# Group-normalized dynamic pointwise convolution with attentions, batch norm and residual add

A Trainium2 kernel in raw Bass, and a series of changes to it. Each change is traced through the code, then its result is given.

The kernel takes images in pairs, one pair per turn, and cuts each image into seven column chunks that live in a ring of 14 SBUF slots. Sync loads and stores chunks. The scalar engine normalizes chunk f into `xn[:, f % 2]`, rounds it to a high part and evacuates products; the vector engine computes statistics, attentions, low parts, the mixed weight and the residual adds. The tensor engine accumulates high and low products in seven PSUM banks, while gpsimd prepares the folded batch-norm constants and adds the residual of the first image by accumulating DMA. Only explicit semaphores order the engines; several of them start from a preset count so that one formula per turn serves every wait.

## The inputs

The reference program's inputs, by name, type and shape:

~~~text
x: float32 [32, 512, 56, 56]
L0_conv_fc_w: float32 [32, 512]
L0_conv_abn_g: float32 [32]
L0_conv_abn_b: float32 [32]
L0_conv_abn_m: float32 [32]
L0_conv_abn_v: float32 [32]
L0_conv_ch_w: float32 [512, 32]
L0_conv_ch_b: float32 [512]
L0_conv_fl_w: float32 [512, 32]
L0_conv_fl_b: float32 [512]
L0_conv_kn_w: float32 [4, 32]
L0_conv_kn_b: float32 [4]
L0_conv_weight: float32 [4, 512, 512]
L0_conv_bn_g: float32 [512]
L0_conv_bn_b: float32 [512]
L0_conv_bn_m: float32 [512]
L0_conv_bn_v: float32 [512]
~~~

## The kernel

This version passes the check below. Parts that the changes do not touch are left out, as marked.

~~~python
import concourse.bass as bass
from concourse import mybir
from contextlib import ExitStack
P = 128
GROUP = 16
HIDDEN = 32
KERNELS = 4
CHUNKS = 7
RING = 2 * CHUNKS
BANKS = 7
X_SCALE = 256.0
W_TOP = 2.0 ** 15
GN_EPS = 1e-5
BN_EPS = 1e-5
def columns(ct):
    sizes = [("fc", ct * HIDDEN), ("heads", (2 * ct + KERNELS) * (HIDDEN + 1)),
             ("bn_v", ct), ("abn_v", HIDDEN), ("abn_g", HIDDEN), ("abn_b", HIDDEN), ("abn_m", HIDDEN),
             ("bn_g", ct), ("bn_b", ct), ("bn_m", ct), ("ident", P)]
    at, where = 0, {}
    for name, n in sizes:
        where[name] = (at, at + n)
        at += n
    return where, at
class Turn:
    def __init__(self, engine, i):
        self.engine, self.i, self.known = engine, i, {}
    def at(self, per_turn, c):
        if isinstance(self.i, int):
            return self.i * per_turn + c
        if per_turn not in self.known:
            self.known[per_turn] = self.engine.snap(self.i * per_turn)
        return self.known[per_turn] + c
def build(nc, x, wt, par, out):
    f32, f16 = mybir.dt.float32, mybir.dt.float16
    ALU, ACT, AX = mybir.AluOpType, mybir.ActivationFunctionType, mybir.AxisListType
    B, C, HW = x.shape
    CT = C // P
    COLS = HW // CHUNKS
    TURNS = B // 2
    HEADS = 2 * CT + KERNELS
# ... lines 41 to 44 left out
    with ctx:
        def sb(name, shape, dt=f32):
            return ctx.enter_context(nc.sbuf_tensor(name, shape, dt))
        def sem(name):
            return ctx.enter_context(nc.semaphore(name))
# ... lines 50 to 54 left out
        w = sb("weight", [P, CT, KERNELS, CT, P])
        mix = sb("mixed_weight", [P, CT, CT, P])
        whi = sb("w_hi", [P, 2, CT, CT, P], f16)
        wlo = sb("w_lo", [P, 2, CT, CT, P], f16)
# ... lines 59 to 61 left out
        SQ = 32
# ... lines 63 to 71 left out
        ve = sb("var_eps", [P, CT])
        ln = sb("ln_var", [P, CT])
        r0 = sb("rstd_guess", [P, CT])
        tmp = sb("newton", [P, CT])
        rstd = sb("rstd", [P, CT])
        nscale = sb("norm_scale", [P, 2, CT])
        nbias = sb("norm_bias", [P, 2, CT])
        pooled = sb("pooled", [P, CT])
        fcp = sb("fc_pooled", [P, CT, HIDDEN])
        fcs = sb("fc_sums", [P, HIDDEN])
        hid = sb("hidden", [P, HIDDEN + 1])
        prod = sb("head_products", [P, HEADS, HIDDEN + 1])
        fca = sb("fc_scaled", [P, CT, HIDDEN])
        hbias = sb("hidden_bias", [P, HIDDEN])
        z = sb("logits", [P, HEADS])
        kmax = sb("kernel_max", [P, 1])
        ez = sb("exp_logits", [P, HEADS])
        sig = sb("sigmoids", [P, 2 * CT])
        ksum = sb("kernel_sum", [P, 1])
        katt = sb("kernel_att", [P, KERNELS])
        catt = sb("channel_att_scaled", [P, CT])
        oscale = sb("out_scale", [P, 2, CT])
# ... lines 94 to 107 left out
        acc = [ctx.enter_context(nc.psum_tensor(f"product_{k}", [P, 512], f32)) for k in range(BANKS)]
        small = ctx.enter_context(nc.psum_tensor("small", [P, 512], f32))
        hid_p = small[:, 256:256 + HIDDEN]
        top_row, top_all = small[0:1, 64:64 + P], small[:, 200:201]
        BLOCK_W = KERNELS * CT * P
# ... lines 113 to 117 left out
        def by_block(tile):
            return tile[:, :, :, :].rearrange("p o t c -> p o (t c)")
        def p_(name):
            return pa[:, where[name][0]:where[name][1]]
        def ring(slot):
            u, n = divmod(slot, CHUNKS)
            return xs[:, u, :, n * COLS:(n + 1) * COLS]
# ... lines 125 to 134 left out
        oscale_ready = sem("oscale_ready")
        first_w_ready = sem("first_w_ready")
        wtop_ready = sem("wtop_ready")
        const_ready = sem("const_ready")
        means_ready = sem("means_ready")
        mv_clear = sem("mv_clear")
        var_ready = sem("var_ready")
        norm_ready = sem("norm_ready")
        pooled_ready = sem("pooled_ready")
        logits_ready = sem("logits_ready")
# ... lines 145 to 149 left out
        add_done = sem("add_done")
        ln_ready = sem("ln_ready")
        guess_ready = sem("guess_ready")
        exp_ready = sem("exp_ready")
        mix0_ready = sem("mix0_ready")
        whi_ready = sem("whi_ready")
        abs_done = sem("abs_done")
        first_whi_ready = sem("first_whi_ready")
        xn_ready = sem("xn_ready")
        hi_ready = sem("hi_ready")
        evac_done = sem("evac_done")
        bn_order = sem("bn_order")
        bn_vars_ready = sem("bn_vars_ready")
        bn_guess_ready = sem("bn_guess_ready")
        bn_ready = sem("bn_ready")
        fca_ready = sem("fca_ready")
        xn0_ready = sem("xn0_ready")
        first_hi_ready = sem("first_hi_ready")
        first_mix0_ready = sem("first_mix0_ready")
        residual_in = sem("residual_in")
        tail_biased = sem("tail_biased")
# ... lines 171 to 176 left out
        NORM_AHEAD, SPLIT_AHEAD = 2, 1
        EARLY_ADDS = CHUNKS
        PIECES = [(0, 0, 1), (0, 1, 3), (0, 3, 5), (0, 5, 7), (1, 0, 2), (1, 2, 4), (1, 4, 6), (1, 6, 7),
                  (2, 0, 1), (2, 1, 3), (2, 3, 5), (2, 5, 7), (3, 0, 2), (3, 2, 4), (3, 4, 6), (3, 6, 7)]
        @block.sync
        def _(sp):
            def load(b, slot):
                n = slot % CHUNKS
                sp.dma_start(ring(slot), x_d[b, :, :, n * COLS:(n + 1) * COLS]).then_inc(chunk_in[slot], 16)
            for j, (t, n, end) in enumerate(PIECES):
                cols = slice(n * COLS, end * COLS)
                sp.dma_start(xs[:, 0, t, cols], x_d[0, :, t, cols]).then_inc(piece_in[j], 16)
            sp.dma_start(pa[:, :], par).then_inc(params_in, 16)
            for o in range(CT):
                sp.dma_start(w[:, o], wt[:, o]).then_inc(weight_in[o], 16)
            for slot in range(CHUNKS, RING):
                load(1, slot)
            def refill(s):
                if s < 2:
                    sp.wait_ge(first_hi_ready, CT * (s + 1))
                if s == 0:
                    sp.wait_ge(xn0_ready, CT)
                else:
                    sp.wait_ge(xn_ready, s + 1)
                load(2, s)
            def product_alone(s):
                sp.wait_ge(evac_done, BANKS + CT * (s + 1))
                sp.dma_start(out_d[0, :, :, s * COLS:(s + 1) * COLS], y[:, s % 2]).then_inc(chunk_out[s], 16)
            def first_half():
                refill(0)
                refill(1)
                refill(2)
# ... lines 209 to 214 left out
            def body(i, last, first=False):
                turn = Turn(sp, i)
                if first:
                    first_half()
                for s in range(EARLY_ADDS if first else 0, RING - 1 if last else RING):
                    n = s % CHUNKS
                    b = 2 * i + s // CHUNKS
                    sp.wait_ge(add_done, turn.at(2 * RING, 4 + 2 * (s + 1)))
                    sp.dma_start(out_d[b, :, :, n * COLS:(n + 1) * COLS], ring(s)).then_inc(chunk_out[s], 16)
                    if not last:
                        sp.wait_ge(chunk_out[s], turn.at(16, 16))
                        load(b + 2, s)
            body(0, False, True)
# ... lines 228 to 230 left out
            for t in range(CT):
                sp.wait_ge(tail_done[t], 1)
                sp.dma_start(out_d[B - 1, :, t, (CHUNKS - 1) * COLS:], ring(RING - 1)[:, t]).then_inc(tail_out[t], 16)
            for s in range(RING):
                sp.wait_ge(chunk_out[s], 16 * (TURNS if s < RING - 1 else TURNS - 1))
            for t in range(CT):
                sp.wait_ge(tail_out[t], 16)
        @block.scalar
        def _(act):
            def norm(turn, f, t, fresh=False):
                u = f // CHUNKS % 2
                if t == 0:
                    act.wait_ge(norm_ready, turn.at(2, f // CHUNKS + 1))
                    if not fresh:
                        act.wait_ge(lo_ready, turn.at(RING, f - 1))
                ins = nc.scalar.activation(xn[:, f % 2, t], ring(f % RING)[:, t], ACT.Identity,
                                           bias=nbias[:, u, t:t + 1], scale=nscale[:, u, t:t + 1])
                if t == CT - 1:
                    ins.then_inc(xn_ready, 1)
            def split(turn, f):
                act.wait_ge(xn_ready, turn.at(RING, f + 1))
                nc.scalar.activation(xhi[:, f % 2], xn[:, f % 2], ACT.Copy).then_inc(hi_ready, 1)
            def evacuate(turn, s, t, first):
                k = 4 * s + t
# ... lines 255 to 263 left out
            def guess(turn, b):
                act.wait_ge(var_ready, turn.at(2, b + 1))
                nc.scalar.activation(ln[:, :], ve[:, :], ACT.Ln).then_inc(ln_ready, 1)
                act.wait_ge(ln_ready, turn.at(2, b + 2))
                nc.scalar.activation(r0[:, :], ln[:, :], ACT.Exp, scale=-0.5).then_inc(guess_ready, 1)
            def exponentials(turn, b):
                act.wait_ge(logits_ready, turn.at(2, b + 1))
                nc.scalar.activation(ez[:, :], z[:, :], ACT.Exp, scale=-1.0).then_inc(exp_ready, 1)
            def first_mix(turn, b):
                act.wait_ge(att_ready, turn.at(2, b + 1))
                if b or not isinstance(turn.i, int):
                    act.wait_ge(wlo_ready, turn.at(2, b))
                nc.scalar.activation(by_block(mix), w[:, :, 0].rearrange("p o t c -> p o (t c)"), ACT.Copy,
                                     scale=katt[:, 0:1]).then_inc(mix0_ready, 1)
            def split_weight(turn, b):
                act.wait_ge(mix_ready, turn.at(2, b))
                for t in range(CT):
                    nc.scalar.activation(whi[:, b % 2, :, t], mix[:, :, t], ACT.Copy,
                                         scale=catt[:, t:t + 1]).then_inc(whi_ready, 1)
            def top(o):
                act.wait_ge(weight_in[o], 16)
                if o:
                    act.wait_ge(abs_done, o)
                nc.scalar.activation(xn_free, w[:, o].rearrange("p k t c -> p (k t c)"), ACT.Abs,
                                     accum_out=wsum[:, o:o + 1]).then_inc(abs_done, 1)
            def first_hi(s, t):
                if s == 0 and t == 0:
                    act.wait_ge(norm_ready, 1)
                nc.scalar.activation(xhi0[:, t] if s == 0 else xhi[:, 1, t], ring(s)[:, t], ACT.Identity,
                                     bias=nbias[:, 0, t:t + 1], scale=nscale[:, 0, t:t + 1]).then_inc(first_hi_ready, 1)
            def mix_first(o):
                if o == 1:
                    act.wait_ge(att_ready, 1)
                nc.scalar.activation(mix[:, o], w[:, o, 0], ACT.Copy,
                                     scale=katt[:, 0:1]).then_inc(first_mix0_ready, 1)
            def weight_hi(o):
                if o == 0:
                    act.wait_ge(catt_ready, 1)
                act.wait_ge(first_mix_ready, o + 1)
                for t in range(CT):
                    nc.scalar.activation(whi[:, 0, o, t], mix[:, o, t], ACT.Copy,
                                         scale=catt[:, t:t + 1]).then_inc(first_whi_ready, 1)
            act.preload_act_table_set("natural_log_exp_and_others")
            act.sem_inc(evac_done, BANKS)
            act.sem_inc(ln_ready, 1)
            act.sem_inc(guess_ready, 1)
            act.sem_inc(whi_ready, CT)
            act.sem_inc(mix0_ready, 1)
            act.sem_inc(xn_ready, 1)
            act.sem_inc(hi_ready, 2)
            start = Turn(act, 0)
            act.wait_ge(bn_vars_ready, 1)
            nc.scalar.activation(ln_all[:, :], v_all[:, :], ACT.Ln).then_inc(bn_guess_ready, 1)
            act.wait_ge(bn_guess_ready, 1)
            nc.scalar.activation(r_all[:, :], ln_all[:, :], ACT.Exp, scale=-0.5).then_inc(bn_guess_ready, 1)
            guess(start, 0)
            top(0)
            top(1)
            exponentials(start, 0)
            top(2)
            mix_first(1)
            first_hi(0, 0)
            top(3)
            mix_first(2)
            first_hi(0, 1)
            first_hi(0, 2)
            first_hi(0, 3)
            weight_hi(0)
            weight_hi(1)
            for t in range(CT):
                first_hi(1, t)
            mix_first(3)
            weight_hi(2)
            weight_hi(3)
            act.wait_ge(abs_done, CT)
            for t in range(CT):
                norm(start, 1, t, True)
            for t in range(CT):
                norm(start, 2, t, True)
            split(start, 2)
            act.wait_ge(oscale_ready, 1)
            def body(i, last, first=False):
                turn = Turn(act, i)
                early = {"guess": (3, 3), "exp": (4, 2), "mix": (4, 2), "split": (5, 3)}
                usual = {"guess": (3, 0), "exp": (4, 0), "mix": (4, 1), "split": (5, 2)}
                for s in range(RING):
                    n, b = s % CHUNKS, s // CHUNKS + 1
                    prepare = not (last and b == 2)
                    at = early if first and b == 1 else usual
                    for t in range(CT):
                        if t == 0 and not (first and s < 2) and not (last and s + SPLIT_AHEAD >= RING):
                            split(turn, s + SPLIT_AHEAD)
                        if not (last and s == RING - 1):
                            evacuate(turn, s, t, first)
                        if last and s == RING - 2:
                            nc.scalar.activation(ring(s + 1)[:, t], ring(s + 1)[:, t], ACT.Identity,
                                                 bias=obias[:, t:t + 1]).then_inc(tail_biased, 1)
                        if not (first and s == 0) and not (last and s + NORM_AHEAD >= RING):
                            norm(turn, s + NORM_AHEAD, t)
                        if prepare:
                            if (n, t) == at["guess"]:
                                guess(turn, b)
                            if (n, t) == at["exp"]:
                                exponentials(turn, b)
                            if (n, t) == at["mix"]:
                                first_mix(turn, b)
                            if (n, t) == at["split"]:
                                split_weight(turn, b)
# ... lines 372 to 376 left out
        def _(dve):
            done = [0]
            def step(ins):
                done[0] += 1
                ins.then_inc(order, 1)
            def after(turn, younger=0):
                dve.wait_ge(order, turn.at(2 * STEPS, done[0] - younger))
            STEPS = 28 + CT
            def stats(turn, f, t):
                if t == 0:
                    loads_before = f // RING + (1 if f % RING >= CHUNKS else 0)
                    dve.wait_ge(chunk_in[f % RING], turn.at(16, 16 * loads_before))
                ins = nc.vector.bn_stats(bst[:, f // CHUNKS % 2, t, f % CHUNKS], ring(f % RING)[:, t])
                if t == CT - 1:
                    ins.then_inc(stats_done, 1)
            def piece_stats(j):
                t, n, end = PIECES[j]
                dve.wait_ge(piece_in[j], 16)
                for n in range(n, end):
                    ins = nc.vector.bn_stats(bst[:, 0, t, n], ring(n)[:, t])
                    if t == CT - 1:
                        ins.then_inc(stats_done, 1)
                    elif n == CHUNKS - 1:
                        ins.then_inc(tile_stats, 1)
                if end < CHUNKS:
                    return
# ... lines 403 to 409 left out
                if t == CT - 1:
                    ins.then_inc(means_ready, 1)
            def split(turn, f):
                dve.wait_ge(hi_ready, turn.at(RING, f + 1))
                nc.vector.tensor_tensor(xlo[:, f % 2], xn[:, f % 2], xhi[:, f % 2], ALU.subtract).then_inc(lo_ready, 1)
            def add(turn, s, half):
                dve.wait_ge(evac_done, turn.at(4 * RING, BANKS + 4 * s + 2 * half + 2))
                two = slice(2 * half, 2 * half + 2)
                nc.vector.tensor_tensor(ring(s)[:, two], ring(s)[:, two], y[:, s % 2, two], ALU.add).then_inc(add_done, 1)
            def newton(turn, r, guess_, v, t):
                step(nc.vector.tensor_tensor(t, guess_, guess_, ALU.mult))
                after(turn)
                step(nc.vector.tensor_tensor(t, t, v, ALU.mult))
                after(turn)
                step(nc.vector.tensor_scalar(t, t, -0.5, 1.5, ALU.mult, ALU.add))
                after(turn)
                step(nc.vector.tensor_tensor(r, guess_, t, ALU.mult))
                after(turn)
            def stats_complete(turn, b):
                dve.wait_ge(stats_done, turn.at(RING, CHUNKS * (b + 1)))
            def channel_means(turn, b):
                for t in range(CT):
                    ins = nc.vector.bn_aggr(mv[:, t], bst[:, b % 2, t].rearrange("p c k -> p (c k)"))
                ins.then_inc(means_ready, 1)
            def halves(tile):
                return tile.rearrange("p (g c) -> p g c", c=GROUP)
            def group_mean(turn, b):
                dve.wait_ge(means_ready, turn.at(2, b + 1))
                step(nc.vector.transpose(turned[:, :], mv[:, :, :].rearrange("p t k -> p (t k)")))
                after(turn)
                step(nc.vector.reduce_sum(group_sum[:, 0], halves(turned[:, :]), AX.X))
                after(turn)
                step(nc.vector.tensor_scalar(back[:, 0], group_sum[:, 0].unsqueeze(2).to_broadcast([P, SQ // GROUP, GROUP]),
                                             1.0 / GROUP, None, ALU.mult))
                after(turn)
            def group_var(turn, b):
# ... lines 446 to 457 left out
                nc.vector.scalar_tensor_tensor(out=ve[:, :], in0=grouped[:, 0, 0:CT, 1], scalar=GN_EPS,
                                               in1=grouped[:, 1, 0:CT, 0], op0=ALU.add,
                                               op1=ALU.add).then_inc(var_ready, 1)
                step(nc.vector.tensor_tensor(dev[:, :], mv[:, 0:CT, 0], grouped[:, 0, 0:CT, 0], ALU.subtract))
                step(nc.vector.tensor_copy(gm[:, :], grouped[:, 0, 0:CT, 0]))
            def norms(turn, b):
                u = b % 2
                dve.wait_ge(guess_ready, turn.at(2, b + 2))
                newton(turn, rstd[:, :], r0[:, :], ve[:, :], tmp[:, :])
                step(nc.vector.tensor_tensor(pooled[:, :], dev[:, :], rstd[:, :], ALU.mult))
                step(nc.vector.tensor_scalar(nscale[:, u], rstd[:, :], X_SCALE, None, ALU.mult))
                after(turn, 1)
                step(nc.vector.tensor_tensor(fcp[:, :, :], fca[:, :, :],
                                             pooled[:, :].unsqueeze(2).to_broadcast([P, CT, HIDDEN]), ALU.mult))
                after(turn)
                nc.vector.tensor_reduce(fcs[:, :], fcp[:, :, :].rearrange("p t a -> p a t"), AX.X,
                                        ALU.add).then_inc(pooled_ready, 1)
                nc.vector.scalar_tensor_tensor(out=nbias[:, u], in0=gm[:, :], scalar=-1.0, in1=nscale[:, u],
                                               op0=ALU.mult, op1=ALU.mult).then_inc(norm_ready, 1)
            def logits(turn, b):
                dve.wait_ge(hid_done, turn.at(2, b + 1))
                step(nc.vector.tensor_tensor(hid[:, 0:HIDDEN], hid_p, hbias[:, :], ALU.add))
                after(turn)
                step(nc.vector.scalar_tensor_tensor(out=prod[:, :, :],
                                                    in0=hid[:, :].unsqueeze(1).to_broadcast([P, HEADS, HIDDEN + 1]),
                                                    scalar=0.0, in1=p_("heads").rearrange("p (j a) -> p j a", a=HIDDEN + 1),
                                                    op0=ALU.max, op1=ALU.mult))
                after(turn)
                step(nc.vector.tensor_reduce(z[:, :], prod[:, :, :], AX.X, ALU.add))
                after(turn)
                step(nc.vector.reduce_max(kmax[:, :], z[:, 2 * CT:HEADS], AX.X))
                after(turn)
                nc.vector.tensor_scalar(z[:, 2 * CT:HEADS], z[:, 2 * CT:HEADS], kmax[:, 0:1], -1.0,
                                        ALU.subtract, ALU.mult).then_inc(logits_ready, 1)
            def attentions(turn, b):
                dve.wait_ge(exp_ready, turn.at(2, b + 1))
                step(nc.vector.reduce_sum(ksum[:, :], ez[:, 2 * CT:HEADS], AX.X))
                step(nc.vector.tensor_scalar(sig[:, :], ez[:, 0:2 * CT], 1.0, None, ALU.add))
                after(turn, 1)
                step(nc.vector.reciprocal(ksum[:, :], ksum[:, :]))
                after(turn, 1)
                step(nc.vector.reciprocal(sig[:, :], sig[:, :]))
                after(turn, 1)
                nc.vector.tensor_scalar(katt[:, :], ez[:, 2 * CT:HEADS], ksum[:, 0:1], None,
                                        ALU.mult).then_inc(att_ready, 1)
            def scaled_attentions(turn, b):
                after(turn)
                step(nc.vector.tensor_tensor(oscale[:, b % 2], sig[:, CT:2 * CT], inv[:, :], ALU.mult))
                return nc.vector.tensor_scalar(catt[:, :], sig[:, 0:CT], wscale[:, 0:1], None, ALU.mult)
            def mix_kernel(turn, b, k):
# ... lines 508 to 510 left out
                else:
                    after(turn)
                ins = nc.vector.scalar_tensor_tensor(out=by_block(mix), in0=w[:, :, k].rearrange("p o t c -> p o (t c)"),
                                                     scalar=katt[:, k:k + 1], in1=by_block(mix),
                                                     op0=ALU.mult, op1=ALU.add)
                if k == KERNELS - 1:
                    ins.then_inc(mix_ready, 1)
                else:
                    step(ins)
            def split_weight(turn, b, t):
                if t == 0:
                    dve.wait_ge(mix_ready, turn.at(2, b))
                dve.wait_ge(whi_ready, turn.at(2 * CT, CT * b + t + 1))
                ins = nc.vector.scalar_tensor_tensor(out=wlo[:, b % 2, :, t], in0=mix[:, :, t], scalar=catt[:, t:t + 1],
                                                     in1=whi[:, b % 2, :, t], op0=ALU.mult, op1=ALU.subtract)
                if t == CT - 1:
                    ins.then_inc(wlo_ready, 1)
                else:
                    step(ins)
            start = Turn(dve, 0)
            dve.sem_inc(add_done, 4 + 2 * EARLY_ADDS)
            nc.vector.memset(mv[:, :, :], 0.0).then_inc(mv_clear, 1)
            nc.vector.memset(hid[:, HIDDEN:HIDDEN + 1], 1.0).then_inc(mv_clear, 1)
            nc.vector.memset(ones[:, :], 1.0).then_inc(const_ready, 1)
            for j in range(len(PIECES)):
                piece_stats(j)
            group_mean(start, 0)
            group_var(start, 0)
            dve.wait_ge(fca_ready, 1)
            norms(start, 0)
            def add_kernel(o, k):
                if k == 1 and o:
                    dve.wait_ge(first_mix0_ready, o)
                else:
                    after(start)
                if k == 1:
                    dve.wait_ge(weight_in[o], 16)
                ins = nc.vector.scalar_tensor_tensor(out=mix[:, o], in0=w[:, o, k], scalar=katt[:, k:k + 1],
                                                     in1=mix[:, o], op0=ALU.mult, op1=ALU.add)
                if k == KERNELS - 1:
                    ins.then_inc(first_mix_ready, 1)
                else:
                    step(ins)
            def first_split(o):
                dve.wait_ge(first_mix_ready, o + 1)
                for t in range(CT):
                    dve.wait_ge(first_whi_ready, CT * o + t + 1)
                    nc.vector.scalar_tensor_tensor(out=wlo[:, 0, o, t], in0=mix[:, o, t], scalar=catt[:, t:t + 1],
                                                   in1=whi[:, 0, o, t],
                                                   op0=ALU.mult, op1=ALU.subtract).then_inc(first_w_ready, 1)
            def first_norm(t):
                if t == 0:
                    dve.wait_ge(norm_ready, 1)
                nc.vector.tensor_scalar(xn0[:, t], ring(0)[:, t], nscale[:, 0, t:t + 1], nbias[:, 0, t:t + 1],
                                        ALU.mult, ALU.add).then_inc(xn0_ready, 1)
            dve.wait_ge(bn_ready, 1)
            first_norm(0)
            logits(start, 0)
            attentions(start, 0)
            dve.wait_ge(att_ready, 1)
            dve.wait_ge(weight_in[0], 16)
            step(nc.vector.tensor_scalar(mix[:, 0], w[:, 0, 0], katt[:, 0:1], None, ALU.mult))
            add_kernel(0, 1)
            add_kernel(0, 2)
            add_kernel(0, 3)
            add_kernel(1, 1)
            add_kernel(1, 2)
            dve.wait_ge(abs_done, CT)
            nc.vector.reduce_sum(wsum1[:, :], wsum[:, :], AX.X).then_inc(wsum_ready, 1)
            add_kernel(1, 3)
            dve.wait_ge(top_moved, 1)
            nc.vector.reduce_max(wtop[:, :], top_row, AX.X).then_inc(wtop_ready, 1)
            first_norm(1)
            dve.wait_ge(top_moved, 2)
            step(nc.vector.tensor_scalar(wall[:, :], top_all, 1e-30, None, ALU.max))
            after(start)
            step(nc.vector.reciprocal(wscale[:, :], wall[:, :]))
            after(start)
            nc.vector.tensor_scalar(catt[:, :], sig[:, 0:CT], wscale[:, 0:1], W_TOP, ALU.mult,
                                    ALU.mult).then_inc(catt_ready, 1)
            step(nc.vector.tensor_scalar(wscale[:, :], wscale[:, :], W_TOP, None, ALU.mult))
            add_kernel(2, 1)
            dve.wait_ge(catt_ready, 1)
            first_split(0)
            add_kernel(2, 2)
            first_split(1)
            add_kernel(2, 3)
            add_kernel(3, 1)
            add_kernel(3, 2)
            add_kernel(3, 3)
            first_norm(2)
            first_norm(3)
            first_split(2)
            dve.wait_ge(xn0_ready, CT)
            dve.wait_ge(first_hi_ready, CT)
            nc.vector.tensor_tensor(xlo0, xn0, xhi0, ALU.subtract).then_inc(lo_ready, 1)
            first_split(3)
            step(nc.vector.tensor_scalar(inv[:, :], inv[:, :], wall[:, 0:1], 1.0 / (W_TOP * X_SCALE), ALU.mult, ALU.mult))
            after(start)
            nc.vector.tensor_tensor(oscale[:, 0], sig[:, CT:2 * CT], inv[:, :], ALU.mult).then_inc(oscale_ready, 1)
            dve.wait_ge(first_hi_ready, 2 * CT)
            dve.wait_ge(xn_ready, 2)
            nc.vector.tensor_tensor(xlo[:, 1], xn[:, 1], xhi[:, 1], ALU.subtract).then_inc(lo_ready, 1)
            dve.sem_inc(wlo_ready, 1)
            split(start, 2)
            before = done[0]
            def stats_at(s, t):
                u, n = divmod(s, CHUNKS)
                near, far = CHUNKS * (u + 1), CHUNKS * (u + 2)
                whole = {(0, 0): near + 3, (0, 2): near + 4, (1, 0): near + 5, (1, 3): near + 6,
                         (2, 2): far, (4, 0): far + 1, (6, 2): far + 2}
                return [(whole[n, t], tile) for tile in range(CT)] if (n, t) in whole else []
            def first_stats_at(s, t):
                whole = {(0, 0): 7, (0, 1): 8, (0, 2): 9, (0, 3): 10, (2, 2): 11, (2, 3): 12, (3, 0): 13,
                         (3, 2): 14, (5, 0): 15, (6, 2): 16}
                return [(whole[s, t], tile) for tile in range(CT)] if (s, t) in whole else []
            def body(i, last, first=False):
                turn = Turn(dve, i)
                done[0] = before
                early = {"means": (3, 1), "mean": (3, 1), "var": (3, 1), "norms": (4, 0), "logits": (4, 2),
                         "att": (4, 3), "mix": [(5, 0), (5, 1), (5, 2)], "split": {(6, 0): (0, 1, 2, 3)}}
                usual = {"means": (2, 0), "mean": (2, 1), "var": (3, 0), "norms": (3, 1), "logits": (3, 3),
                         "att": (4, 1), "mix": [(4, 2), (5, 0), (5, 1)], "split": {(5, 3): (0, 1), (6, 0): (2, 3)}}
                for s in range(RING):
                    n, b = s % CHUNKS, s // CHUNKS + 1
                    prepare = not (last and b == 2)
                    at = early if first and b == 1 else usual
                    for t in range(CT):
                        if (n, t) == (2, 0) and prepare and at is usual:
                            stats_complete(turn, b)
                        if t == 0 and s and not (first and s - 1 < EARLY_ADDS):
                            add(turn, s - 1, 1)
                        for f, tile in (first_stats_at if first and s < CHUNKS else stats_at)(s, t):
                            if not (last and f >= RING):
                                stats(turn, f, tile)
                        if prepare and (n, t) == at["norms"]:
                            norms(turn, b)
                        if prepare and (n, t) == at["att"]:
                            attentions(turn, b)
                            step(scaled_attentions(turn, b))
                        if t == 1 and not (first and s < 2) and not (last and s + SPLIT_AHEAD >= RING):
                            split(turn, s + SPLIT_AHEAD)
                        if t == 2 and not (first and s < EARLY_ADDS) and not (last and s == RING - 1):
                            add(turn, s, 0)
                        if prepare:
                            if (n, t) == at["means"]:
                                if at is early:
                                    stats_complete(turn, b)
                                channel_means(turn, b)
                            if (n, t) == at["mean"]:
                                group_mean(turn, b)
                            if (n, t) == at["var"]:
                                group_var(turn, b)
                            if (n, t) == at["logits"]:
                                logits(turn, b)
                            if (n, t) in at["mix"]:
                                mix_kernel(turn, b, 1 + at["mix"].index((n, t)))
                            if (n, t) in at["split"]:
                                for j in at["split"][n, t]:
                                    split_weight(turn, b, j)
                    if s == CHUNKS - 1:
                        assert done[0] - before == STEPS, done[0] - before
                if not last:
                    add(turn, RING - 1, 1)
                    return
                for t in range(CT):
                    k = CT * (RING - 1) + t
                    dve.wait_ge(tail_biased, t + 1)
                    dve.wait_ge(mm_done, turn.at(4 * RING, k + 1))
                    nc.vector.scalar_tensor_tensor(out=ring(RING - 1)[:, t], in0=acc[k % BANKS][:, 0:COLS],
                                                   scalar=oscale[:, 1, t:t + 1], in1=ring(RING - 1)[:, t],
                                                   op0=ALU.mult, op1=ALU.add).then_inc(tail_done[t], 1)
            body(0, False, True)
            with nc.Fori(1, TURNS - 1, engines=[mybir.EngineType.DVE], head_slot={mybir.EngineType.DVE: 0}) as i:
                body(i, False)
            body(TURNS - 1, True)
        @block.gpsimd
        def _(pool):
            done = [0]
            def step(ins):
                done[0] += 1
                ins.then_inc(bn_order, 1)
            def after():
                pool.wait_ge(bn_order, done[0])
            pool.wait_ge(params_in, 16)
            nc.gpsimd.tensor_scalar(v_all[:, :], pa[:, where["bn_v"][0]:where["abn_v"][1]], BN_EPS, None,
                                    ALU.add).then_inc(bn_vars_ready, 1)
            pool.wait_ge(bn_guess_ready, 2)
            step(nc.gpsimd.tensor_tensor(t_all[:, :], r_all[:, :], r_all[:, :], ALU.mult))
            after()
            step(nc.gpsimd.tensor_tensor(t_all[:, :], t_all[:, :], v_all[:, :], ALU.mult))
            after()
            step(nc.gpsimd.tensor_scalar(t_all[:, :], t_all[:, :], -0.5, 1.5, ALU.mult, ALU.add))
            after()
            step(nc.gpsimd.tensor_tensor(rs_all[:, :], r_all[:, :], t_all[:, :], ALU.mult))
            after()
            step(nc.gpsimd.tensor_tensor(arow[:, :], p_("abn_g"), rs_all[:, CT:V36], ALU.mult))
            step(nc.gpsimd.tensor_tensor(inv[:, :], p_("bn_g"), rs_all[:, 0:CT], ALU.mult))
            after()
            nc.gpsimd.tensor_tensor(fca[:, :, :], p_("fc").rearrange("p (t a) -> p t a", t=CT),
                                    arow[:, :].unsqueeze(1).to_broadcast([P, CT, HIDDEN]), ALU.mult).then_inc(fca_ready, 1)
            step(nc.gpsimd.tensor_tensor(hbias[:, :], p_("abn_m"), arow[:, :], ALU.mult))
            step(nc.gpsimd.tensor_tensor(obias[:, :], p_("bn_m"), inv[:, :], ALU.mult))
            after()
            step(nc.gpsimd.tensor_tensor(hbias[:, :], p_("abn_b"), hbias[:, :], ALU.subtract))
            after()
            nc.gpsimd.tensor_tensor(obias[:, :], p_("bn_b"), obias[:, :], ALU.subtract).then_inc(bn_ready, 1)
            def residual(s):
                cols = slice(s * COLS, (s + 1) * COLS)
                pool.wait_ge(chunk_out[s], 16)
                pool.dma_start(out_d[0, :, :, cols], x_d[0, :, :, cols], accum_op=ALU.add).then_inc(residual_in, 16)
            for s in range(EARLY_ADDS):
                residual(s)
            pool.wait_ge(residual_in, 16 * EARLY_ADDS)
        @block.tensor
        def _(pe):
            def hidden(turn, b):
                pe.wait_ge(pooled_ready, turn.at(2, b + 1))
                nc.tensor.matmul(hid_p, ones[:, :], fcs[:, :], start=True, stop=True).then_inc(hid_done, 1)
            start = Turn(pe, 0)
            pe.wait_ge(params_in, 16)
            pe.wait_ge(const_ready, 1)
            hidden(start, 0)
            def keep_awake(n):
                for _ in range(n):
                    nc.tensor.matmul(acc[BANKS - 1][:, 0:2 * P], awake[:, 0:P], awake[:, :], start=True, stop=True)
            keep_awake(40)
            pe.wait_ge(wsum_ready, 1)
            nc.tensor.matmul(top_row, wsum1[:, 0:1], p_("ident"), start=True, stop=True).then_inc(top_moved, 1)
            keep_awake(5)
            pe.wait_ge(wtop_ready, 1)
            nc.tensor.matmul(top_all, ones[0:1, :], wtop[0:1, 0:1], start=True, stop=True).then_inc(top_moved, 1)
            keep_awake(9)
            def product(turn, s, o):
# ... lines 745 to 752 left out
                for t in range(CT):
# ... lines 754 to 756 left out
                    ins = nc.tensor.matmul(bank, wlo[:, u, o, t], hi, start=False, stop=(t == CT - 1))
                ins.then_inc(mm_done, 1)
            def first_bank(s, o):
                return acc[(CT * s + o) % BANKS][:, 0:COLS]
            def first_high(s, o, t):
                if t == 0:
                    pe.wait_ge(evac_done, CT * s + o + 1)
                hi = xhi0[:, t] if s == 0 else xhi[:, 1, t]
                pe.wait_ge(first_hi_ready, CT * s + t + 1)
                pe.wait_ge(first_whi_ready, CT * o + t + 1)
                nc.tensor.matmul(first_bank(s, o), whi[:, 0, o, t], hi, start=(t == 0), stop=False)
            def first_weight_low(s, o, t):
                hi = xhi0[:, t] if s == 0 else xhi[:, 1, t]
                pe.wait_ge(first_w_ready, CT * o + t + 1)
                nc.tensor.matmul(first_bank(s, o), wlo[:, 0, o, t], hi, start=False, stop=False)
            def first_low(s, o):
                lo = xlo0 if s == 0 else xlo[:, 1]
                pe.wait_ge(lo_ready, s + 1)
                for t in range(CT):
                    ins = nc.tensor.matmul(first_bank(s, o), whi[:, 0, o, t], lo[:, t], start=False, stop=(t == CT - 1))
                ins.then_inc(mm_done, 1)
            def first_products():
                for o in (0, 1):
                    for t in range(CT):
                        first_high(0, o, t)
                    for t in range(CT):
                        first_weight_low(0, o, t)
                for t in range(CT):
                    for o in (0, 1):
                        first_high(1, o, t)
                        first_weight_low(1, o, t)
                for s in (0, 1):
                    for t in range(CT):
                        first_high(s, 2, t)
                for s in (0, 1):
# ... lines 792 to 806 left out
            def body(i, last, first=False):
                turn = Turn(pe, i)
                if first:
                    first_products()
                for s in range(2 if first else 0, RING):
                    n, b = s % CHUNKS, s // CHUNKS + 1
                    prepare = not (last and b == 2)
                    for o in range(CT):
                        product(turn, s, o)
                        if prepare and (n, o) == ((4, 1) if first and b == 1 else (3, 2)):
                            hidden(turn, b)
# ... lines 818 to 821 left out
def kernel(x, L0_conv_fc_w, L0_conv_abn_g, L0_conv_abn_b, L0_conv_abn_m, L0_conv_abn_v, L0_conv_ch_w, L0_conv_ch_b,
# ... lines 823 to 828 left out
    B, C, H, W = x.shape
    CT = C // P
# ... lines 831 to 833 left out
    def put(name, a):
        a = np.asarray(a)
        lo, hi = where[name]
        par[:, lo:hi] = a.reshape(-1, hi - lo)
    def by_channel(a):
        a = np.asarray(a)
        return np.swapaxes(a.reshape(CT, P, *a.shape[1:]), 0, 1)
    def everywhere(a):
        a = np.asarray(a)
        return np.broadcast_to(a, (P, *a.shape))
# ... lines 844 to 856 left out
    args = [nc.dram_tensor(n, a.shape, mybir.dt.from_np(a.dtype), kind="ExternalInput").ap() for n, a in arrays.items()]
    out = nc.dram_tensor("out", (B, C, H * W), mybir.dt.float32, kind="ExternalOutput").ap()
# ... lines 859 to 862 left out
~~~

## The check

Each version is built for the chip and then run in the instruction-level simulator with its race detector on. The run must end, and the outputs must be finite and agree with the reference within bounds. A version can fail by a data race (a PSUM bank conflict among them), a semaphore race, a deadlock, NaN or inf, wrong values, a read of memory that it has not written, or a refusal by the build. The simulator fills memory that was never written with NaN and refuses most reads of bytes that still belong to an earlier tile.

## Change 1, to the kernel above

~~~diff
--- before.py
+++ after.py
@@ -335,9 +335,6 @@
             mix_first(3)
             weight_hi(2)
             weight_hi(3)
-            act.wait_ge(abs_done, CT)
-            for t in range(CT):
-                norm(start, 1, t, True)
             for t in range(CT):
                 norm(start, 2, t, True)
             split(start, 2)
@@ -715,6 +712,13 @@
             step(nc.gpsimd.tensor_tensor(hbias[:, :], p_("abn_b"), hbias[:, :], ALU.subtract))
             after()
             nc.gpsimd.tensor_tensor(obias[:, :], p_("bn_b"), obias[:, :], ALU.subtract).then_inc(bn_ready, 1)
+            pool.wait_ge(norm_ready, 1)
+            pool.wait_ge(abs_done, CT)
+            pool.wait_ge(catt_ready, 1)
+            for t in range(CT):
+                ins = nc.gpsimd.tensor_scalar(xn[:, 1, t], ring(1)[:, t], nscale[:, 0, t:t + 1], nbias[:, 0, t:t + 1],
+                                              ALU.mult, ALU.add)
+            ins.then_inc(xn_ready, 1)
             def residual(s):
                 cols = slice(s * COLS, (s + 1) * COLS)
                 pool.wait_ge(chunk_out[s], 16)
~~~

Normalization of chunk 1 into `xn[:, 1]` moves from the scalar engine to gpsimd, which waits on `norm_ready`, `abs_done` and `catt_ready` and then increments `xn_ready`. Two things are to be checked: whether every wait on `xn_ready` is met only after the `xn` chunk it stands for is written, and whether `norm(start, 2, t, True)` stays ordered after the `top` writes to `xn_free` without the removed `abs_done` wait.

`act.sem_inc(xn_ready, 1)` presets the count to 1. Two engines now add to it: the last of the four gpsimd instructions, for chunk 1, and the t = 3 instruction of `norm(start, 2, t, True)`, for chunk 2. `refill(1)` waits for `first_hi_ready` 8, which the scalar engine supplies, and then `sp.wait_ge(xn_ready, s + 1)`, which is 2. The scalar engine's path to `norm(start, 2, t, True)` has no wait on the gpsimd normalization, so 1 + 1 = 2 can come from chunk 2 alone. Sync then issues `load(2, 1)` into `ring(1)` while gpsimd may still read it.

`dve.wait_ge(xn_ready, 2)` has the same fault for reading `xn[:, 1]`. Sync stands at its wait sooner: after `xn0_ready` reaches 4 it issues one load, while the vector engine still has `first_split(2)`, `first_split(3)` and the `oscale` steps.

For the second place, `dve.wait_ge(abs_done, CT)` precedes the `catt` instruction, and `weight_hi(0)` waits `catt_ready` 1 ahead of `norm(start, 2, t, True)`. All four `top` writes are therefore complete; only the `xn_ready` count breaks.

Verdict: it fails with a semaphore race.

Result: the version failed with a semaphore race.

~~~text
SemaphoreRace: SP (I-85) waits for semaphore $177 xn_ready >= 2, which can be met by Pool (I-2753) (incremented it to 2) and also by Activation (I-476) (incremented it to 3): on hardware the wait may pass after either.
~~~

## Change 2, to the kernel above

~~~diff
--- before.py
+++ after.py
@@ -156,6 +156,7 @@
         abs_done = sem("abs_done")
         first_whi_ready = sem("first_whi_ready")
         xn_ready = sem("xn_ready")
+        first_xn_ready = sem("first_xn_ready")
         hi_ready = sem("hi_ready")
         evac_done = sem("evac_done")
         bn_order = sem("bn_order")
@@ -196,6 +197,8 @@
                     sp.wait_ge(first_hi_ready, CT * (s + 1))
                 if s == 0:
                     sp.wait_ge(xn0_ready, CT)
+                elif s == 1:
+                    sp.wait_ge(first_xn_ready, 1)
                 else:
                     sp.wait_ge(xn_ready, s + 1)
                 load(2, s)
@@ -309,7 +312,7 @@
             act.sem_inc(guess_ready, 1)
             act.sem_inc(whi_ready, CT)
             act.sem_inc(mix0_ready, 1)
-            act.sem_inc(xn_ready, 1)
+            act.sem_inc(xn_ready, 2)
             act.sem_inc(hi_ready, 2)
             start = Turn(act, 0)
             act.wait_ge(bn_vars_ready, 1)
@@ -335,9 +338,6 @@
             mix_first(3)
             weight_hi(2)
             weight_hi(3)
-            act.wait_ge(abs_done, CT)
-            for t in range(CT):
-                norm(start, 1, t, True)
             for t in range(CT):
                 norm(start, 2, t, True)
             split(start, 2)
@@ -609,7 +609,7 @@
             after(start)
             nc.vector.tensor_tensor(oscale[:, 0], sig[:, CT:2 * CT], inv[:, :], ALU.mult).then_inc(oscale_ready, 1)
             dve.wait_ge(first_hi_ready, 2 * CT)
-            dve.wait_ge(xn_ready, 2)
+            dve.wait_ge(first_xn_ready, 1)
             nc.vector.tensor_tensor(xlo[:, 1], xn[:, 1], xhi[:, 1], ALU.subtract).then_inc(lo_ready, 1)
             dve.sem_inc(wlo_ready, 1)
             split(start, 2)
@@ -715,6 +715,13 @@
             step(nc.gpsimd.tensor_tensor(hbias[:, :], p_("abn_b"), hbias[:, :], ALU.subtract))
             after()
             nc.gpsimd.tensor_tensor(obias[:, :], p_("bn_b"), obias[:, :], ALU.subtract).then_inc(bn_ready, 1)
+            pool.wait_ge(norm_ready, 1)
+            pool.wait_ge(abs_done, CT)
+            pool.wait_ge(catt_ready, 1)
+            for t in range(CT):
+                ins = nc.gpsimd.tensor_scalar(xn[:, 1, t], ring(1)[:, t], nscale[:, 0, t:t + 1], nbias[:, 0, t:t + 1],
+                                              ALU.mult, ALU.add)
+            ins.then_inc(first_xn_ready, 1)
             def residual(s):
                 cols = slice(s * COLS, (s + 1) * COLS)
                 pool.wait_ge(chunk_out[s], 16)
~~~

Normalization of chunk 1 into `xn[:, 1]` moves to gpsimd, which signals a new semaphore `first_xn_ready`, while `xn_ready` is preset to 2. Two things are to be checked: whether every reader and later writer of `xn[:, 1]`, and the refill of `ring(1)`, is ordered after the gpsimd writes, and whether each remaining `xn_ready` wait still matches its chunk with the preset of 2.

Gpsimd writes `xn[:, 1, t]` for t = 0 to 3, and the last instruction raises `first_xn_ready` to 1. By the Trainium skill's page "GPSIMD Engine Reference", an instruction completes when all eight cores are done, and a core starts the next one after finishing its share, so that increment covers all four. The reader, the subtract into `xlo[:, 1]`, stands behind `dve.wait_ge(first_xn_ready, 1)` and raises `lo_ready` from 1 to 2. The next writer of these bytes is `norm` of chunk 3, which waits for `lo_ready` at f - 1 = 2. `refill(1)` waits for `first_hi_ready` 8, the scalar reads of `ring(1)`, and for `first_xn_ready` 1, the gpsimd reads.

`xn_ready` is now raised by the scalar engine alone. From the preset 2, `norm(start, 2, t, True)` makes 3, the value that `refill(2)` and `split(start, 2)` ask for. The first body normalizes chunks 3 to 15, 13 increments, ending at 16. Chunk 2 of the next turn makes 17, and `turn.at(RING, f + 1)` is 14 + 3 = 17. Each count still names its chunk.

Verdict: it passes the check.

Result: the version passed the check.

## Change 3, on top of change 2

~~~diff
--- before.py
+++ after.py
@@ -8,6 +8,7 @@
 CHUNKS = 7
 RING = 2 * CHUNKS
 BANKS = 7
+HEAD_PADDING = 12
 X_SCALE = 256.0
 W_TOP = 2.0 ** 15
 GN_EPS = 1e-5
@@ -78,6 +79,7 @@
         nbias = sb("norm_bias", [P, 2, CT])
         pooled = sb("pooled", [P, CT])
         fcp = sb("fc_pooled", [P, CT, HIDDEN])
+        padding = sb("padding", [P, HEAD_PADDING])
         fcs = sb("fc_sums", [P, HIDDEN])
         hid = sb("hidden", [P, HIDDEN + 1])
         prod = sb("head_products", [P, HEADS, HIDDEN + 1])
@@ -295,7 +297,7 @@
                 nc.scalar.activation(xhi0[:, t] if s == 0 else xhi[:, 1, t], ring(s)[:, t], ACT.Identity,
                                      bias=nbias[:, 0, t:t + 1], scale=nscale[:, 0, t:t + 1]).then_inc(first_hi_ready, 1)
             def mix_first(o):
-                if o == 1:
+                if o == 2:
                     act.wait_ge(att_ready, 1)
                 nc.scalar.activation(mix[:, o], w[:, o, 0], ACT.Copy,
                                      scale=katt[:, 0:1]).then_inc(first_mix0_ready, 1)
@@ -322,16 +324,15 @@
             guess(start, 0)
             top(0)
             top(1)
+            first_hi(0, 0)
             exponentials(start, 0)
             top(2)
-            mix_first(1)
-            first_hi(0, 0)
             top(3)
-            mix_first(2)
             first_hi(0, 1)
             first_hi(0, 2)
             first_hi(0, 3)
             weight_hi(0)
+            mix_first(2)
             weight_hi(1)
             for t in range(CT):
                 first_hi(1, t)
@@ -529,6 +530,8 @@
                     step(ins)
             start = Turn(dve, 0)
             dve.sem_inc(add_done, 4 + 2 * EARLY_ADDS)
+            for k in range(HEAD_PADDING):
+                nc.vector.memset(padding[:, k:k + 1], 0.0)
             nc.vector.memset(mv[:, :, :], 0.0).then_inc(mv_clear, 1)
             nc.vector.memset(hid[:, HIDDEN:HIDDEN + 1], 1.0).then_inc(mv_clear, 1)
             nc.vector.memset(ones[:, :], 1.0).then_inc(const_ready, 1)
@@ -539,12 +542,10 @@
             dve.wait_ge(fca_ready, 1)
             norms(start, 0)
             def add_kernel(o, k):
-                if k == 1 and o:
-                    dve.wait_ge(first_mix0_ready, o)
+                if k == 1 and o > 1:
+                    dve.wait_ge(first_mix0_ready, o - 1)
                 else:
                     after(start)
-                if k == 1:
-                    dve.wait_ge(weight_in[o], 16)
                 ins = nc.vector.scalar_tensor_tensor(out=mix[:, o], in0=w[:, o, k], scalar=katt[:, k:k + 1],
                                                      in1=mix[:, o], op0=ALU.mult, op1=ALU.add)
                 if k == KERNELS - 1:
@@ -568,16 +569,15 @@
             logits(start, 0)
             attentions(start, 0)
             dve.wait_ge(att_ready, 1)
-            dve.wait_ge(weight_in[0], 16)
-            step(nc.vector.tensor_scalar(mix[:, 0], w[:, 0, 0], katt[:, 0:1], None, ALU.mult))
-            add_kernel(0, 1)
-            add_kernel(0, 2)
-            add_kernel(0, 3)
-            add_kernel(1, 1)
-            add_kernel(1, 2)
+            for o in (0, 1):
+                dve.wait_ge(weight_in[o], 16)
+                step(nc.vector.tensor_scalar(mix[:, o], w[:, o, 0], katt[:, 0:1], None, ALU.mult))
+                if o == 0:
+                    for k in range(1, KERNELS):
+                        add_kernel(0, k)
             dve.wait_ge(abs_done, CT)
             nc.vector.reduce_sum(wsum1[:, :], wsum[:, :], AX.X).then_inc(wsum_ready, 1)
-            add_kernel(1, 3)
+            add_kernel(1, 1)
             dve.wait_ge(top_moved, 1)
             nc.vector.reduce_max(wtop[:, :], top_row, AX.X).then_inc(wtop_ready, 1)
             first_norm(1)
@@ -588,13 +588,17 @@
             after(start)
             nc.vector.tensor_scalar(catt[:, :], sig[:, 0:CT], wscale[:, 0:1], W_TOP, ALU.mult,
                                     ALU.mult).then_inc(catt_ready, 1)
-            step(nc.vector.tensor_scalar(wscale[:, :], wscale[:, :], W_TOP, None, ALU.mult))
-            add_kernel(2, 1)
+            add_kernel(1, 2)
+            add_kernel(1, 3)
             dve.wait_ge(catt_ready, 1)
             first_split(0)
+            step(nc.vector.tensor_scalar(wscale[:, :], wscale[:, :], W_TOP, None, ALU.mult))
+            dve.wait_ge(weight_in[2], 16)
+            add_kernel(2, 1)
+            first_split(1)
             add_kernel(2, 2)
-            first_split(1)
             add_kernel(2, 3)
+            dve.wait_ge(weight_in[3], 16)
             add_kernel(3, 1)
             add_kernel(3, 2)
             add_kernel(3, 3)
@@ -681,7 +685,7 @@
                                                    scalar=oscale[:, 1, t:t + 1], in1=ring(RING - 1)[:, t],
                                                    op0=ALU.mult, op1=ALU.add).then_inc(tail_done[t], 1)
             body(0, False, True)
-            with nc.Fori(1, TURNS - 1, engines=[mybir.EngineType.DVE], head_slot={mybir.EngineType.DVE: 0}) as i:
+            with dve.Fori(1, TURNS - 1) as i:
                 body(i, False)
             body(TURNS - 1, True)
         @block.gpsimd
@@ -717,7 +721,7 @@
             nc.gpsimd.tensor_tensor(obias[:, :], p_("bn_b"), obias[:, :], ALU.subtract).then_inc(bn_ready, 1)
             pool.wait_ge(norm_ready, 1)
             pool.wait_ge(abs_done, CT)
-            pool.wait_ge(catt_ready, 1)
+            pool.wait_ge(first_w_ready, 2 * CT)
             for t in range(CT):
                 ins = nc.gpsimd.tensor_scalar(xn[:, 1, t], ring(1)[:, t], nscale[:, 0, t:t + 1], nbias[:, 0, t:t + 1],
                                               ALU.mult, ALU.add)
@@ -786,6 +790,7 @@
                 for o in (0, 1):
                     for t in range(CT):
                         first_high(0, o, t)
+                for o in (0, 1):
                     for t in range(CT):
                         first_weight_low(0, o, t)
                 for t in range(CT):
~~~

The start-up order on the scalar, vector and tensor engines is rearranged, `mix[:, 1]` is begun on the vector engine, gpsimd waits on `first_w_ready`, padding memsets are added, and the loop becomes `dve.Fori`. Two things are to be checked: whether the waits among `mix_first`, `weight_hi`, `add_kernel` and `first_split` form no cycle, and whether the renumbered `first_mix0_ready` and `order` waits cover every `mix` and `wscale` access.

`weight_hi(0)` needs `catt_ready` 1 and `first_mix_ready` 1; `weight_hi(1)` needs `first_mix_ready` 2. The vector engine issues `add_kernel(0, 3)`, the `catt` instruction and `add_kernel(1, 3)` before `first_split(0)`. After `norms(start, 0)` their inputs from the scalar and tensor engines are `exp_ready` 1, from `exponentials`, and `abs_done` 4, from `top` calls, all ahead of `weight_hi(0)`, and `hid_done` 1 and `top_moved` 2, from matmuls ahead of `first_products`. `add_kernel(2, 1)` needs `mix_first(2)`, queued behind `weight_hi(0)`. `add_kernel(3, 1)` needs `mix_first(3)`, queued before `weight_hi(2)`, which needs `first_mix_ready` 3 from `add_kernel(2, 3)`. Gpsimd's `first_w_ready` 8 comes from the first two splits. Every wait looks back along this chain, so no circle closes.

`mix_first` runs for o = 2 and 3 and makes `first_mix0_ready` 1 and 2, which `o - 1` asks for. `mix[:, 0]` and `mix[:, 1]` begin with a `step` on the vector engine, and `after(start)` in each `add_kernel(0, k)` and `add_kernel(1, k)` waits for all counted steps. `after(start)` covers the reciprocal into `wscale`; its rescaling follows `dve.wait_ge(catt_ready, 1)`, when the old value has been read. The memsets write only `padding`.

Verdict: it passes the check.

Result: the version passed the check.

## Change 4, on top of change 3

~~~diff
--- before.py
+++ after.py
@@ -721,7 +721,7 @@
             nc.gpsimd.tensor_tensor(obias[:, :], p_("bn_b"), obias[:, :], ALU.subtract).then_inc(bn_ready, 1)
             pool.wait_ge(norm_ready, 1)
             pool.wait_ge(abs_done, CT)
-            pool.wait_ge(first_w_ready, 2 * CT)
+            pool.wait_ge(catt_ready, 1)
             for t in range(CT):
                 ins = nc.gpsimd.tensor_scalar(xn[:, 1, t], ring(1)[:, t], nscale[:, 0, t:t + 1], nbias[:, 0, t:t + 1],
                                               ALU.mult, ALU.add)
@@ -790,7 +790,6 @@
                 for o in (0, 1):
                     for t in range(CT):
                         first_high(0, o, t)
-                for o in (0, 1):
                     for t in range(CT):
                         first_weight_low(0, o, t)
                 for t in range(CT):
~~~

Gpsimd waits on `catt_ready` instead of `first_w_ready` before normalizing chunk 1, and for blocks 0 and 1 of chunk 0 `first_products` issues each block's `first_weight_low` directly after its `first_high`. Two things are to be checked: whether the remaining gpsimd waits order its writes to `xn[:, 1]` after every earlier access of those bytes, and whether the `first_w_ready` and `first_whi_ready` waits can all be met in the new tensor-engine order.

Each `top(o)` writes `xn_free` on the scalar engine and adds 1 to `abs_done`, so gpsimd's `pool.wait_ge(abs_done, CT)` holds it until all four writes are complete. `norm_ready` 1 covers `nscale` and `nbias`. The dropped count of 8 stood for `first_split(0)` and `first_split(1)`, which read `mix`, `catt` and `whi` and write `wlo`, tensors with allocations of their own. `norm(start, 2, t, True)` writes the other half, `xn[:, 0]`. The subtract that reads `xn[:, 1]` comes after `dve.wait_ge(first_xn_ready, 1)`. The gpsimd writes stay ordered on both sides.

On the tensor engine the order is now `first_whi_ready` 1 to 4, `first_w_ready` 1 to 4, `first_whi_ready` 5 to 8, `first_w_ready` 5 to 8. `weight_hi(0)` and `weight_hi(1)` supply the first kind after `catt_ready` 1 and `first_mix_ready` 1 and 2. `first_split(0)` and `first_split(1)` supply the second; between them `add_kernel(2, 1)` waits for `mix_first(2)`, which sits behind `weight_hi(0)`. The tensor engine's own inputs to that chain, `hid_done` and `top_moved` 2, are issued before `first_products`. All sixteen waits can be met.

Verdict: it passes the check.

Result: the version passed the check.
